# A change to a kernel

A Trainium2 kernel in Tile for eight cores. Each change is traced through the code before it is run; then its result is given, and at the end why.

## The reference

~~~python
import numpy as np
import jax
import jax.numpy as jnp
def _softmax(x, axis=-1):
    return jax.nn.softmax(x, axis=axis)
def _gelu(x):
    return jax.nn.gelu(x, approximate=True)
def _silu(x):
    return jax.nn.silu(x)
def _sigmoid(x):
    return jax.nn.sigmoid(x)
def _layernorm(x, axis=-1, eps=1e-05):
    m = jnp.mean(x, axis=axis, keepdims=True)
    v = jnp.var(x, axis=axis, keepdims=True)
    return (x - m) / jnp.sqrt(v + eps)
def _scatter_add(tgt, idx, src, axis=0):
    return tgt.at[idx].add(src)
def _segment_sum(src, seg, n):
    return jax.ops.segment_sum(src, seg, n)
kernel_name = 'mk_sandwich_d1_jaxref_r8_29403e'
def setup_float32(seed: int=0):
    np.random.seed(seed)
    _w = jnp.asarray
    def _L0_attn_setup():
        import jax, jax.numpy as jnp
        import numpy as np
        import math
        B, L, D, H = (32, 64, 512, 32)
        HD = D // H
        key = jax.random.key(0)
        ks = jax.random.split(key, 9)
        s = 1.0 / math.sqrt(D)
        return {'x': jax.random.normal(ks[0], (B, L, D), jnp.float32), 'Wq': jax.random.normal(ks[1], (D, D), jnp.float32) * s, 'bq': jax.random.normal(ks[2], (D,), jnp.float32) * s, 'Wk': jax.random.normal(ks[3], (D, D), jnp.float32) * s, 'bk': jax.random.normal(ks[4], (D,), jnp.float32) * s, 'Wv': jax.random.normal(ks[5], (D, D), jnp.float32) * s, 'bv': jax.random.normal(ks[6], (D,), jnp.float32) * s, 'Wo': jax.random.normal(ks[7], (D, D), jnp.float32) * s, 'bo': jax.random.normal(ks[8], (D,), jnp.float32) * s}
    _L0_attn_in = _L0_attn_setup()
    def _L0_ffn_setup():
        import jax, jax.numpy as jnp
        import numpy as np
        THRESH_FACTOR = 0.7
        def _bitlinear(x, w, scale):
            w_abs = jnp.abs(w)
            thr = jnp.mean(w_abs) * THRESH_FACTOR
            wq = jnp.sign(w) * (w_abs > thr).astype(w.dtype)
            w_scaled = wq * scale
            return jnp.einsum('bsd,od->bso', x, w_scaled)
        key = jax.random.key(0)
        k1, k2, k3, k4 = jax.random.split(key, 4)
        dim, hidden = (512, 2048)
        x = jax.random.normal(k1, (2, 256, dim), dtype=jnp.float32)
        gate_w = jax.random.normal(k2, (hidden, dim), dtype=jnp.float32) / np.sqrt(dim)
        up_w = jax.random.normal(k3, (hidden, dim), dtype=jnp.float32) / np.sqrt(dim)
        down_w = jax.random.normal(k4, (dim, hidden), dtype=jnp.float32) / np.sqrt(hidden)
        return {'x': x, 'gate_w': gate_w, 'gate_scale': jnp.ones((hidden, 1), jnp.float32), 'up_w': up_w, 'up_scale': jnp.ones((hidden, 1), jnp.float32), 'down_w': down_w, 'down_scale': jnp.ones((dim, 1), jnp.float32)}
    _L0_ffn_in = _L0_ffn_setup()
    _d = {'L0_attn_x': _L0_attn_in['x'], 'L0_attn_Wq': _L0_attn_in['Wq'], 'L0_attn_bq': _L0_attn_in['bq'], 'L0_attn_Wk': _L0_attn_in['Wk'], 'L0_attn_bk': _L0_attn_in['bk'], 'L0_attn_Wv': _L0_attn_in['Wv'], 'L0_attn_bv': _L0_attn_in['bv'], 'L0_attn_Wo': _L0_attn_in['Wo'], 'L0_attn_bo': _L0_attn_in['bo'], 'L0_ffn_gate_w': _L0_ffn_in['gate_w'], 'L0_ffn_gate_scale': _L0_ffn_in['gate_scale'], 'L0_ffn_up_w': _L0_ffn_in['up_w'], 'L0_ffn_up_scale': _L0_ffn_in['up_scale'], 'L0_ffn_down_w': _L0_ffn_in['down_w'], 'L0_ffn_down_scale': _L0_ffn_in['down_scale']}
    _x0 = _d['L0_attn_x']
    _d['L0_attn_x'] = jax.random.normal(jax.random.fold_in(jax.random.key(0), 1), (2, 512, 512), dtype=_x0.dtype)
    del _x0
    return _d
def reference_float32(L0_attn_x, L0_attn_Wq, L0_attn_bq, L0_attn_Wk, L0_attn_bk, L0_attn_Wv, L0_attn_bv, L0_attn_Wo, L0_attn_bo, L0_ffn_gate_w, L0_ffn_gate_scale, L0_ffn_up_w, L0_ffn_up_scale, L0_ffn_down_w, L0_ffn_down_scale):
    def _L0_attn_ref(x, Wq, bq, Wk, bk, Wv, bv, Wo, bo):
        import jax, jax.numpy as jnp
        import numpy as np
        import math
        B, L, D, H = (32, 64, 512, 32)
        HD = D // H
        b, l, d = x.shape
        h, hd = (H, HD)
        q = (x @ Wq.T + bq).reshape(b, l, h, hd).transpose(0, 2, 1, 3)
        k = (x @ Wk.T + bk).reshape(b, l, h, hd).transpose(0, 2, 1, 3)
        v = (x @ Wv.T + bv).reshape(b, l, h, hd).transpose(0, 2, 1, 3)
        scores = jnp.einsum('bhqd,bhkd->bhqk', q, k) / math.sqrt(hd)
        causal = jnp.tril(jnp.ones((l, l), bool))
        scores = jnp.where(causal, scores, -jnp.inf)
        att = jax.nn.softmax(scores, axis=-1)
        out = jnp.einsum('bhqk,bhkd->bhqd', att, v)
        out = out.transpose(0, 2, 1, 3).reshape(b, l, d)
        return out @ Wo.T + bo
    def _L0_ffn_ref(x, gate_w, gate_scale, up_w, up_scale, down_w, down_scale):
        import jax, jax.numpy as jnp
        import numpy as np
        THRESH_FACTOR = 0.7
        def _bitlinear(x, w, scale):
            w_abs = jnp.abs(w)
            thr = jnp.mean(w_abs) * THRESH_FACTOR
            wq = jnp.sign(w) * (w_abs > thr).astype(w.dtype)
            w_scaled = wq * scale
            return jnp.einsum('bsd,od->bso', x, w_scaled)
        gate = _bitlinear(x, gate_w, gate_scale)
        up = _bitlinear(x, up_w, up_scale)
        hidden = jax.nn.silu(gate) * up
        out = _bitlinear(hidden, down_w, down_scale)
        return out
    x = L0_attn_x
    x = x + _layernorm(_L0_attn_ref(_layernorm(x, axis=-1), L0_attn_Wq, L0_attn_bq, L0_attn_Wk, L0_attn_bk, L0_attn_Wv, L0_attn_bv, L0_attn_Wo, L0_attn_bo), axis=-1)
    x = x + _layernorm(_L0_ffn_ref(_layernorm(x, axis=-1), L0_ffn_gate_w, L0_ffn_gate_scale, L0_ffn_up_w, L0_ffn_up_scale, L0_ffn_down_w, L0_ffn_down_scale), axis=-1)
    return x
_drawn_inputs = setup_float32
def setup_float32(seed=0):
    import zlib
    import numpy as np
    out = dict(_drawn_inputs(seed))
    spreads = {'L0_ffn_gate_scale': (1.0, 0.2),
     'L0_ffn_up_scale': (1.0, 0.2),
     'L0_ffn_down_scale': (1.0, 0.2)}
    factors = {}
    for name, (base, spread) in spreads.items():
        noise = np.random.default_rng([zlib.crc32(name.encode()), seed]).standard_normal(out[name].shape)
        drawn = base * np.exp(spread * noise) if base else spread * noise
        out[name] = jnp.asarray(drawn.astype(out[name].dtype))
    for name, factor in factors.items():
        out[name] = (out[name] * factor).astype(out[name].dtype)
    return out
def setup_inputs():
    return {k: jnp.asarray(v).astype(jnp.bfloat16) for k, v in setup_float32(0).items()}
def reference(**inputs):
    out = reference_float32(**{k: v.astype(jnp.float32) for k, v in inputs.items()})
    return jax.tree.map(lambda v: v.astype(jnp.bfloat16), out)
~~~

## The kernel

This version passes the check below. Parts that the changes do not touch are left out, as marked.

~~~python
import concourse.bass as bass
from concourse import mybir
BF = mybir.dt.bfloat16
F32 = mybir.dt.float32
I32 = mybir.dt.int32
ET = mybir.EngineType
ALU = mybir.AluOpType
ACTF = mybir.ActivationFunctionType
AX = mybir.AxisListType
RG = [list(range(8))]
ALL = ("core_a", "core_b", "hbm")
HG = ("core_b", "hbm")
BIG = -1.0e30
SAFE = 75.0
def input_shard_spec():
    return {
        "L0_attn_x": (None, ALL, None),
        "L0_attn_Wq": (HG, None), "L0_attn_bq": (HG,),
        "L0_attn_Wk": (HG, None), "L0_attn_bk": (HG,),
        "L0_attn_Wv": (HG, None), "L0_attn_bv": (HG,),
        "L0_attn_Wo": (ALL, None),
        "L0_ffn_gate_w": (ALL, None),
        "L0_ffn_up_w": (ALL, None), "L0_ffn_up_scale": (ALL, None),
        "L0_ffn_down_w": (None, ALL),
    }
def kernel(tc, ins, outs):
    nc = tc.nc
    out = outs[0]
    V, A, T, G, S = nc.vector, nc.scalar, nc.tensor, nc.gpsimd, nc.sync
# ... lines 30 to 36 left out
    ):
        man = tc.manual_schedule(engines={ET.Pool, ET.SP, ET.PE, ET.Activation, ET.DVE})
        man.__enter__()
        x = sb.tile([128, 512], BF, name="x")
        S.dma_start(out=x[:], in_=ins["L0_attn_x"].rearrange("b t d -> (b t) d"))
        A.preload_act_table_set("natural_log_exp_and_others")
        wqkv = sb.tile([128, 3, 512], BF, name="wqkv")
        for i, n in enumerate(("Wk", "Wq", "Wv")):
            S.dma_start(out=wqkv[:, i, :], in_=ins["L0_attn_" + n][:, :])
        gw = sb.tile([128, 2, 512], BF, name="gw")
        S.dma_start(out=gw[:], in_=ins["L0_ffn_gate_w"].rearrange("(t p) d -> p t d", p=128))
        uw = sb.tile([128, 2, 512], BF, name="uw")
        S.dma_start(out=uw[:], in_=ins["L0_ffn_up_w"].rearrange("(t p) d -> p t d", p=128))
        dw = sb.tile([128, 4, 256], BF, name="dw")
        S.dma_start(out=dw[:], in_=ins["L0_ffn_down_w"].rearrange("(t p) d -> p t d", p=128))
        vecs = cp.tile([128, 1], BF, name="vecs")
        with nc.allow_non_contiguous_dma("small vector"):
            S.dma_start(out=vecs[:, 0:1], in_=ins["L0_attn_bq"].rearrange("(p o) -> p o", o=1))
        bvr = cp.tile([1, 4, 128], BF, name="bvr")
        S.dma_start(out=bvr[:], in_=ins["L0_attn_bv"].rearrange("(o r d) -> o r d", o=1, r=1).broadcast_to([1, 4, 128]))
        wo = sb.tile([64, 512], BF, name="wo")
        S.dma_start(out=wo[:], in_=ins["L0_attn_Wo"][:, :])
        gsr = cp.tile([16, 128], BF, name="gsr")
        S.dma_start(out=gsr[:], in_=ins["L0_ffn_gate_scale"].rearrange("(r p) o -> r (p o)", p=128))
        usb = cp.tile([128, 2], BF, name="usb")
        with nc.allow_non_contiguous_dma("small vector"):
            S.dma_start(out=usb[:], in_=ins["L0_ffn_up_scale"].rearrange("(t p) o -> p (t o)", p=128))
        scd = cp.tile([128, 512], BF, name="scd")
        S.dma_start(out=scd[:], in_=ins["L0_ffn_down_scale"].rearrange("h o -> (o h)").partition_broadcast(128))
        bor = cp.tile([1, 512], BF, name="bor")
        S.dma_start(out=bor[:], in_=ins["L0_attn_bo"].rearrange("(o d) -> o d", o=1))
        xh = []
        for h in range(2):
            t = sb.tile([128, 256], BF, name="xh%d" % h)
# ... lines 71 to 74 left out
        idn = cp.tile([128, 128], BF, name="idn")
# ... lines 76 to 78 left out
        maskq = cp.tile([128, 128], BF, name="maskq")
# ... lines 80 to 82 left out
        maskk = cp.tile([128, 128], BF, name="maskk")
# ... lines 84 to 86 left out
        epst = cp.tile([128, 1], F32, name="epst")
        V.memset(epst[:], 1e-5)
        nhalf = cp.tile([128, 1], F32, name="nhalf")
        V.memset(nhalf[:], -0.5)
        onesf = cp.tile([128, 128], F32, name="onesf")
        V.memset(onesf[:], 1.0 / (2048 * 512))
        ones = cp.tile([128, 128], BF, name="ones")
        V.memset(ones[:], 1.0)
        sl = sb.tile([128, 2, 2, 256], BF, name="sl")
        V.memset(sl[:], 0.0)
        dpat = cp.tile([128, 2, 32], BF, name="dpat")
# ... lines 98 to 100 left out
        vz = sb.tile([128, 4, 4, 2, 32], BF, name="vz")
        V.memset(vz[:], 0.0)
        xg = sb.tile([128, 4, 8, 64], BF, name="xg")
        ms_all = sb.tile([128, 8, 3], F32, name="ms_all")
        og = [sb.tile([128, 8, 32], BF, name="og%d" % h) for h in range(2)]
        wgu = [[sb.tile([128, 8, 4, 128], BF, name="wgu%d%d" % (t, g)) for g in range(2)] for t in range(2)]
        wdn = [sb.tile([128, 8, 512], BF, name="wdn%d" % t) for t in range(2)]
        wot = sb.tile([128, 8, 4, 64], BF, name="wot")
        fin = [sb.tile([128, 8, 256], BF, name="fin%d" % h) for h in range(2)]
# ... lines 110 to 113 left out
        sem = list(cc.sems)
        def gather(dst, src):
            n = dst
            nd = len(src.shape) - 1
            ax = " ".join("abc"[:nd])
            s = sem.pop()
            if nd > 1:
                dst = dst.rearrange("p r %s -> p r (%s)" % (ax, ax))
                src = src.rearrange("p %s -> p (%s)" % (ax, ax))
            cc.remote_dma_broadcast_einops(dst, src, remote_sem=s, repeat="R p f -> S p R f")
            cc.wait_inc(s, 16, acquire=[n])
        dm = cp.tile([128, 2, 8, 64], BF, name="dm")
# ... lines 126 to 130 left out
        mvx, xc = [], []
        def residual_moments():
            for h in range(2):
                m = sb.tile([128, 2], F32, name="mvx%d" % h)
                for b in range(2):
                    for d in range(2):
                        r = 64 * d + 32 * b
                        G.tensor_copy(out=m[r:r + 32, :], in_=mv1[64 * b + 32 * h:64 * b + 32 * h + 32, :])
                G.tensor_scalar(out=m[:, 1:2], in0=m[:, 1:2], scalar1=1e-5, scalar2=None, op0=ALU.add)
                mvx.append(m)
        def residual(h):
            c = sb.tile([128, 256], F32, name="xc%d" % h)
            G.tensor_scalar(out=c[:], in0=xh[h][:], scalar1=mvx[h][:, 0:1], scalar2=None, op0=ALU.subtract)
            xc.append(c)
        def stats(src, nm):
            st = wk.tile([src.shape[0], 6], F32, name=nm + "st")
            V.bn_stats(out=st[:], in_=src)
            mv = sb.tile([src.shape[0], 2], F32, name=nm + "mv")
            V.bn_aggr(out=mv[:], in_=st[:])
            return mv
        mv = stats(x[:], "l1")
        pm = cp.tile([128, 2], F32, name="pm")
        V.reduce_sum(out=pm[:], in_=idn[:].rearrange("p (j a d) -> p a j d", j=4, a=2), axis=AX.XY)
        pmq = cp.tile([128, 2], F32, name="pmq")
        V.tensor_scalar(out=pmq[:], in0=pm[:], scalar1=0.25, scalar2=None, op0=ALU.mult)
        hself = cp.tile([128, 8], F32, name="hself")
        V.reduce_sum(out=hself[:], in_=idn[:].rearrange("p (h d) -> p h d", h=8), axis=AX.X)
        hsel = cp.tile([128, 8], BF, name="hsel")
        V.tensor_copy(out=hsel[:], in_=hself[:])
        lnv = wk.tile([128, 1], F32, name="lnv")
        A.activation(out=lnv[:], in_=mv[:, 1:2], func=ACTF.Ln, bias=epst[:])
        rs1 = wk.tile([128, 1], F32, name="rs1")
        A.activation(out=rs1[:], in_=lnv[:], func=ACTF.Exp, scale=-0.5)
        xn = sb.tile([128, 512], BF, name="xn")
        V.tensor_scalar(out=xn[:], in0=x[:], scalar1=mv[:, 0:1], scalar2=rs1[:], op0=ALU.subtract, op1=ALU.mult)
        wT = sb.tile([128, 3, 4, 128], BF, name="wT")
        def w_transpose(i, cpy):
            tq = ps_m.tile([128, 4, 128], BF, name="tq", tag="m")
            for k in range(4):
                T.transpose(tq[:, k, :], wqkv[:, i, 128 * k:128 * k + 128], idn[:])
            cpy(out=wT[:, i, :, :], in_=tq[:])
        def warm(n, w=512):
            wm = ps_m.tile([128, 512], F32, name="wm", tag="m")
            for _ in range(n):
                T.matmul(wm[:, 0:w], lhsT=idn[:], rhs=wT[:, 0].rearrange("p k c -> p (k c)")[:, 0:w],
                         start=True, stop=True)
        w_transpose(0, A.copy)
        xnt = sb.tile([128, 8, 4, 64], BF, name="xnt")
        tps = [ps_s.tile([128, 3 if i == 0 else 1, 128], BF, name="tp%d" % i, tag="s") for i in range(2)]
# ... lines 180 to 190 left out
        msum = sb.tile([128, 3], F32, name="msum")
        for i, w in enumerate((gw, uw)):
            junk = wk.tile([128, 1024], BF, name="junk")
            A.activation(out=junk[:], in_=w[:].rearrange("p a b -> p (a b)"), func=ACTF.Abs,
                         accum_out=msum[:, i:i + 1])
        V.tensor_reduce(out=msum[:, 2:3], in_=dw[:].rearrange("p a b -> p (a b)"), axis=AX.X, op=ALU.add,
                        apply_absolute_value=True)
        gather(ms_all[:], msum[:])
        w_transpose(1, A.copy)
        w_transpose(2, V.tensor_copy)
        raw = [sb.tile([128, 2, 4, 128], BF, name="raw%d" % t) for t in range(3)]
        def raw_gu(t, cpy):
            tr = ps_s.tile([128, 2, 4, 128], BF, name="tr", tag="s")
            for g, w in enumerate((gw, uw)):
                for k in range(4):
                    T.transpose(tr[:, g, k, :], w[:, t, 128 * k:128 * k + 128], idn[:])
            cpy(out=raw[t][:], in_=tr[:])
        raw_gu(0, V.tensor_copy)
        raw_gu(1, V.tensor_copy)
        wot_s = sb.tile([128, 4, 64], BF, name="wot_s")
        tw = ps_m.tile([128, 4, 64], BF, name="tw", tag="m")
        for k in range(4):
            T.transpose(tw[:, k, :], wo[:, 128 * k:128 * k + 128], idn[0:64, 0:64])
        A.copy(out=wot_s[:], in_=tw[:])
        gather(wot[:], wot_s[:])
        residual(0)
        bqf = cp.tile([128, 1], F32, name="bqf")
        V.tensor_copy(out=bqf[:], in_=vecs[:])
        bqm = cp.tile([128, 1], F32, name="bqm")
        V.tensor_tensor(out=bqm[:], in0=bqf[:], in1=pmq[:, 1:2], op=ALU.mult)
        usf = cp.tile([128, 2], F32, name="usf")
        V.tensor_copy(out=usf[:], in_=usb[:])
        pms = ps_s.tile([128, 24], F32, name="pms", tag="s")
        T.matmul(pms[:], lhsT=onesf[:], rhs=ms_all[:].rearrange("p r c -> p (r c)"), start=True, stop=True)
        tg = ps_m.tile([128, 16], BF, name="tg", tag="m")
        T.transpose(tg[:], gsr[:], idn[0:16, 0:16])
        gsc = cp.tile([128, 16], F32, name="gsc")
        A.copy(out=gsc[:], in_=tg[:])
        mean = sb.tile([128, 3], F32, name="mean")
        V.reduce_sum(out=mean[:], in_=pms[:].rearrange("p (r c) -> p c r", r=8), axis=AX.X)
        thr = sb.tile([128, 2, 3], F32, name="thr")
        for s_ in range(2):
            V.tensor_scalar(out=thr[:, s_, :], in0=mean[:], scalar1=(0.7 if s_ == 0 else -0.7), scalar2=None,
                            op0=ALU.mult)
        def ternary_ops(t, i):
            dst = sb.tile([128, 512], BF, name="tern%d%d" % (t, i))
            src = (raw[t][:, i] if i < 2 else raw[2][:, t]).rearrange("p k c -> p (k c)")
            gt = sb.tile([128, 512], BF, name="gt%d%d" % (t, i))
            lt = sb.tile([128, 512], BF, name="lt%d%d" % (t, i))
            hi, lo = thr[:, 0, i:i + 1], thr[:, 1, i:i + 1]
            if i < 2:
                return dst, [
                    lambda: V.tensor_scalar(out=gt[:], in0=src, scalar1=hi, scalar2=None, op0=ALU.is_gt),
                    lambda: V.tensor_scalar(out=lt[:], in0=src, scalar1=lo, scalar2=None, op0=ALU.is_lt),
                    lambda: V.tensor_tensor(out=dst[:], in0=gt[:], in1=lt[:], op=ALU.subtract)]
            us = usf[:, t:t + 1]
            return dst, [
                lambda: V.tensor_scalar(out=gt[:], in0=src, scalar1=hi, scalar2=us, op0=ALU.is_gt, op1=ALU.mult),
                lambda: V.tensor_scalar(out=lt[:], in0=src, scalar1=lo, scalar2=us, op0=ALU.is_lt, op1=ALU.mult),
                lambda: V.tensor_tensor(out=gt[:], in0=gt[:], in1=lt[:], op=ALU.subtract),
                lambda: V.tensor_tensor(out=dst[:], in0=gt[:], in1=scd[:], op=ALU.mult)]
        w_c00, ops00 = ternary_ops(0, 0)
        ops00[0]()
        qz = sb.tile([128, 2, 512], BF, name="qz")
        kT = sb.tile([128, 512], BF, name="kT")
        sq = sb.tile([128, 2, 512], BF, name="sq")
        sk = sb.tile([128, 512], BF, name="sk")
        pk = [ps_o.tile([128, 256], F32, name="pk%d" % i, tag="po%d" % i) for i in range(2)]
        pq = [ps_m.tile([128, 256], F32, name="pq%d" % i, tag="m") for i in range(2)]
        def k_proj(i):
            for k in range(4):
                T.matmul(pk[i][:], lhsT=wT[:, 0, k, :], rhs=xg[:, k, 4 * i:4 * i + 4, :].rearrange("p r t -> p (r t)"),
                         start=(k == 0), stop=(k == 3))
        def q_proj(i):
            for k in range(4):
                T.matmul(pq[i][:], lhsT=wT[:, 1, k, :],
                         rhs=xg[:, k, :, 32 * i:32 * i + 32], start=(k == 0), stop=(k == 3))
        def q_evac(i, a):
            V.tensor_scalar(out=qz[:, a, 256 * i:256 * i + 256], in0=pq[i][:], scalar1=bqf[:],
                            scalar2=pmq[:, a:a + 1], op0=ALU.add, op1=ALU.mult)
# ... lines 271 to 273 left out
        q_evac(0, 0)
        A.copy(out=kT[:, 0:256], in_=pk[0][:])
        A.activation(out=qz[:, 1, 0:256], in_=pq[0][:], func=ACTF.Identity, scale=pmq[:, 1:2], bias=bqm[:])
        ops00[1]()
        ops00[2]()
        gather(wgu[0][0][:].rearrange("p r k c -> p r (k c)"), w_c00[:])
        V.tensor_copy(out=kT[:, 256:512], in_=pk[1][:])
        G.tensor_tensor(out=sk[:], in0=kT[:], in1=kT[:], op=ALU.mult)
        def segs(u):
            if u < 2:
                return [(u, 0, 0), (u, 1, 256)]
            return [(a, kb, 256 * a + 128 * (kb - 2)) for a in range(2) for kb in (2, 3)]
        po = [None, None]
        units = [(h, jp, u) for h in range(2) for jp in range(2) for u in range(3)]
        sps, pts = {}, {}
        def s_unit(i):
            h, jp, u = units[i]
            ps = ps_s.tile([128, 2, 512], F32, name="ps", tag="s")
            for (a, kb, o) in segs(u):
                n = 256 - 64 * kb
                for jj in range(2):
                    g = slice(32 * (2 * jp + jj), 32 * (2 * jp + jj) + 32)
                    T.matmul(ps[:, jj, o:o + n], lhsT=kT[g, 128 * kb:128 * kb + 128],
                             rhs=qz[g, a, 256 * h + 64 * kb:256 * h + 256], start=True, stop=True,
                             tile_position=(g.start, 0))
            sps[i] = ps
        def e_unit(i):
            h, jp, u = units[i]
            ps = sps.pop(i)
            pt = wk.tile([128, 2, 512], BF, name="pt", bufs=8)
            if u < 2:
                A.activation(out=pt[:, :, 0:448], in_=ps[:, :, 0:448], func=ACTF.Exp)
            else:
                A.activation(out=pt[:].rearrange("p j (g c) -> p j g c", c=256)[:, :, :, 0:192],
                             in_=ps[:].rearrange("p j (g c) -> p j g c", c=256)[:, :, :, 0:192], func=ACTF.Exp)
            pts[i] = pt
        def d_unit(i):
            h, jp, u = units[i]
            pt = pts[i]
            if u < 2:
                blk = pt[:].rearrange("p j (g c) -> p (j g) c", c=256)[:, :, 0:64]
            else:
                blk = pt[:].rearrange("p j (g c) -> p (j g) c", c=128)[:, :, 0:64]
            (G if u < 2 else V).tensor_tensor(out=blk, in0=blk, in1=dm[:, h, 0:blk.shape[1], :], op=ALU.mult)
        def pv_unit(i):
            h, jp, u = units[i]
            pt = pts.pop(i)
            if jp == 0 and u == 0:
                po[h] = ps_o.tile([128, 2, 256], F32, name="po%d" % h)
                if h == 1:
                    T.matmul(po[h][:].rearrange("p a q -> p (a q)"), lhsT=idn[:],
                             rhs=sl[:, h].rearrange("p a q -> p (a q)"), start=True, stop=False,
                             skip_group_check=True)
            for (a, kb, o) in segs(u):
                n = 256 - 64 * kb
                for jj in range(2):
                    last = (u == 2 and a == 1 and kb == 3)
                    first = (h == 0 and u == 0 and kb == 0)
                    c0 = 64 * jp + 32 * jj
                    c1 = 64 * (1 - jp) + 32 * jj
                    T.matmul(po[h][c0:c0 + 32, 0, 64 * kb:256], lhsT=vz[:, kb, 2 * jp + jj, a, :],
                             rhs=pt[:, jj, o:o + n], start=first, stop=last, tile_position=(0, c0),
                             skip_group_check=True)
                    T.matmul(po[h][c1:c1 + 32, 1, 64 * kb:256], lhsT=dpat[:, a, :],
                             rhs=pt[:, jj, o:o + n], start=first, stop=last, tile_position=(0, c1),
                             skip_group_check=True)
        def normalise(h):
            lnd = wk.tile([128, 256], F32, name="lnd")
            A.activation(out=lnd[:], in_=po[h][:, 1, :], func=ACTF.Ln)
            rec = wk.tile([128, 256], F32, name="rec")
            A.activation(out=rec[:], in_=lnd[:], func=ACTF.Exp, scale=-1.0)
            ot = sb.tile([128, 256], BF, name="ot%d" % h)
            for i in range(2):
                r0, r1 = 64 * i, 64 * (1 - i)
                V.tensor_tensor(out=ot[r0:r0 + 64, :], in0=po[h][r0:r0 + 64, 0, :], in1=rec[r1:r1 + 64, :],
                                op=ALU.mult)
            s = sem.pop()
            cc.remote_dma_broadcast_einops(og[h][:], ot[:].rearrange("p (s t) -> p s t", s=8), remote_sem=s,
                                           rearrange="R p S f -> S p R f")
            cc.wait_inc(s, 16, acquire=[og[h][:]])
        def proj_mm(h):
            pp = ps_o.tile([128, 512], F32, name="pp%d" % h, tag="po%d" % h)
            for k in (-1, 0, 1, 2, 3):
                for d in range(2):
                    for b in range(2):
                        r = 64 * d + 32 * b
                        if k < 0:
                            lhsT, rhs = ones[0:1, 0:32], bor[:, 256 * d:256 * d + 256]
                        else:
                            lhsT, rhs = og[h][:, 4 * b + k, :], wot[:, 4 * d:4 * d + 4, k, :]
                        T.matmul(pp[r:r + 32, 0:256], lhsT=lhsT, rhs=rhs, start=(k < 0), stop=(k == 3),
                                 tile_position=(0, r), skip_group_check=True)
            return pp
        def moments(pp, nm, cov=None):
            n = 6 if cov is None else 7
            st = sb.tile([128, 2, 8], F32, name=nm + "st")
            V.bn_stats(out=st[:, 0, 0:6], in_=pp[:, 0:256])
            if cov is not None:
                junk = wk.tile([128, 256], BF, name="cvj")
                V.scalar_tensor_tensor(out=junk[:], in0=pp[:, 0:256], scalar=2.0 / 512, in1=cov, op0=ALU.mult,
                                       op1=ALU.mult, accum_out=st[:, 0, 6:7])
            for i in range(2):
                V.tensor_copy(out=st[64 * i:64 * i + 64, 1, 0:n], in_=st[64 - 64 * i:128 - 64 * i, 0, 0:n])
            mm = sb.tile([128, 4], F32, name=nm + "mm")
            V.bn_aggr(out=mm[:, 0:2], in_=st[:, :, 0:6])
            V.tensor_scalar(out=mm[:, 3:4], in0=mm[:, 1:2], scalar1=1e-5, scalar2=None, op0=ALU.add)
            if cov is not None:
                V.tensor_tensor(out=mm[:, 2:3], in0=st[:, 0, 6:7], in1=st[:, 1, 6:7], op=ALU.add)
            rs = sb.tile([128, 1], F32, name=nm + "rs")
            G.tensor_tensor(out=rs[:], in0=mm[:, 3:4], in1=nhalf[:], op=ALU.pow)
            return mm, rs
        def ln23(h, pp, mm, rs2):
            t = sb.tile([128, 5], F32, name="l3t%d" % h)
            V.scalar_tensor_tensor(out=t[:, 0:1], in0=rs2[:], scalar=mm[:, 1:2], in1=mm[:, 2:3], op0=ALU.mult,
                                   op1=ALU.add)
            V.scalar_tensor_tensor(out=t[:, 2:3], in0=t[:, 0:1], scalar=rs2[:], in1=mvx[h][:, 1:2], op0=ALU.mult,
                                   op1=ALU.add)
            rs3 = sb.tile([128, 1], F32, name="rs3%d" % h)
            G.tensor_tensor(out=rs3[:], in0=t[:, 2:3], in1=nhalf[:], op=ALU.pow)
            V.tensor_tensor(out=t[:, 3:4], in0=mm[:, 0:1], in1=rs2[:], op=ALU.mult)
            x1c = sb.tile([128, 256], F32, name="x1c%d" % h)
            V.scalar_tensor_tensor(out=x1c[:], in0=pp[:, 0:256], scalar=rs2[:], in1=xc[h][:], op0=ALU.mult,
                                   op1=ALU.add)
            G.tensor_tensor(out=t[:, 4:5], in0=mvx[h][:, 0:1], in1=t[:, 3:4], op=ALU.subtract)
            xn2 = sb.tile([128, 256], BF, name="xn2%d" % h)
            V.tensor_scalar(out=xn2[:], in0=x1c[:], scalar1=t[:, 3:4], scalar2=rs3[:], op0=ALU.subtract, op1=ALU.mult)
            return x1c, xn2, t[:, 4:5]
        def ln3_t(h, xn2):
            xT = sb.tile([128, 4, 64], BF, name="xT%d" % h)
            t2 = ps_m.tile([128, 2, 128], BF, name="t2", tag="m")
            for k in range(2):
                T.transpose(t2[:, k, :], xn2[:, 128 * k:128 * k + 128], idn[:])
            V.tensor_copy(out=xT[:].rearrange("p (d k) t -> p d k t", d=2),
                          in_=t2[:].rearrange("p k (d t) -> p d k t", d=2))
            return xT
        def x1_wide(h, x1c, bias):
            x1w = sb.tile([128, 256], F32, name="x1w%d" % h)
            A.activation(out=x1w[:], in_=x1c[:], func=ACTF.Identity, bias=bias)
            return x1w
        hid = [sb.tile([128, 16, 64], BF, name="hid%d" % h) for h in range(2)]
        SUB = ((0, 4), (4, 4), (8, 4), (12, 2), (14, 2))
        def up_mm(h, xT, u):
            m0, n = SUB[u]
            pg = ps_s.tile([128, 2, 512], F32, name="pg", tag="s")
            for g in range(2):
                for i in range(n):
                    t, r = (m0 + i) // 8, (m0 + i) % 8
                    for k in range(4):
                        T.matmul(pg[:, g, 64 * i:64 * i + 64], lhsT=wgu[t][g][:, r, k, :],
                                 rhs=xT[:, k, :], start=(k == 0), stop=(k == 3))
            return pg
        def up_act(h, pg, u):
            m0, n = SUB[u]
            sg = wk.tile([128, 256], F32, name="sg")
            for i in range(n):
                m = 2 * ((m0 + i) % 8) + (m0 + i) // 8
                A.activation(out=sg[:, 64 * i:64 * i + 64], in_=pg[:, 0, 64 * i:64 * i + 64], func=ACTF.Silu,
                             scale=gsc[:, m:m + 1])
            V.tensor_tensor(out=hid[h][:, m0:m0 + n, :].rearrange("p a b -> p (a b)"),
                            in0=pg[:, 1, 0:64 * n], in1=sg[:, 0:64 * n], op=ALU.mult)
        def down_mm(h):
            pd = ps_m.tile([128, 512], F32, name="pd", tag="m")
            for m in range(16):
                for d in range(2):
                    T.matmul(pd[64 * d:64 * d + 64, 0:256], lhsT=hid[h][:, m, :],
                             rhs=wdn[m // 8][:, m % 8, 256 * d:256 * d + 256],
                             start=(m == 0), stop=(m == 15), tile_position=(0, 64 * d), skip_group_check=True)
            return pd
        def finish(h, pd, x1w, mm, rs):
            y = wk.tile([128, 256], F32, name="y")
            V.tensor_scalar(out=y[:], in0=pd[:, 0:256], scalar1=mm[:, 0:1], scalar2=None, op0=ALU.subtract)
            yo = sb.tile([128, 256], BF, name="yo%d" % h)
            V.scalar_tensor_tensor(out=yo[:], in0=y[:], scalar=rs[:], in1=x1w[:], op0=ALU.mult, op1=ALU.add)
            gather(fin[h][:], yo[:])
        PRE = 6
        s_unit(0)
        e_unit(0)
        d_unit(0)
        V.tensor_tensor(out=sq[:, :, 0:256], in0=qz[:, :, 0:256], in1=qz[:, :, 0:256], op=ALU.mult)
        q_proj(1)
        s_unit(1)
        e_unit(1)
        d_unit(1)
        pv = ps_o.tile([128, 4, 128], F32, name="pv", tag="po0")
        T.matmul(pv[:].rearrange("p t c -> p (t c)"), lhsT=ones[0:1, :], rhs=bvr[:].rearrange("p r d -> p (r d)"),
                 start=True, stop=False, skip_group_check=True)
        def v_proj(t):
            for k in range(4):
                T.matmul(pv[:, t, :], lhsT=xg[:, k, 2 * t:2 * t + 2, :].rearrange("p r t -> p (r t)"),
                         rhs=wT[:, 2, k, :], start=False, stop=(k == 3), skip_group_check=True)
        pn = ps_o.tile([128, 2, 4, 8], F32, name="pn", tag="po1")
        def q_norms(ts):
            for t in ts:
                for a in range(2):
                    T.matmul(pn[:, 0, t, :], lhsT=sq[:, a, 128 * t:128 * t + 128], rhs=hsel[:], start=(a == 0),
                             stop=(a == 1))
        for a in range(2):
            q_evac(1, a)
        V.tensor_tensor(out=sq[:, :, 256:512], in0=qz[:, :, 256:512], in1=qz[:, :, 256:512], op=ALU.mult)
        v_proj(0)
        s_unit(2)
        e_unit(2)
        v_proj(1)
        v_proj(2)
        s_unit(3)
        e_unit(3)
        v_proj(3)
        q_norms((0, 1))
        for t in range(4):
            T.matmul(pn[:, 1, t, :], lhsT=sk[:, 128 * t:128 * t + 128], rhs=hsel[:], start=True, stop=True)
        q_norms((2, 3))
        warm(2, 256)
        todo = []
        dst = {}
        for (t, i) in ((0, 1), (1, 0), (1, 1), (0, 2), (1, 2)):
            w, ops = ternary_ops(t, i)
            out_ = (wgu[t][i][:].rearrange("p r k c -> p r (k c)") if i < 2 else wdn[t][:])
            dst[(t, i)] = (out_, w[:])
            todo += ops
        def dve(n):
            for _ in range(min(n, len(todo))):
                todo.pop(0)()
        dve(2)
        nmx = sb.tile([128, 2], BF, name="nmx")
        V.tensor_reduce(out=nmx[:], in_=pn[:].rearrange("p i t h -> p i (t h)"), axis=AX.X, op=ALU.max)
        pb = ps_m.tile([1, 2, 128], BF, name="pb", tag="m")
        for i in range(2):
            T.transpose(pb[:, i, :], nmx[:, i:i + 1], idn[:])
        s_unit(4)
        e_unit(4)
        dve(1)
        gather(*dst[(0, 1)])
        bmx = sb.tile([1, 2], F32, name="bmx")
        V.tensor_reduce(out=bmx[:], in_=pb[:], axis=AX.X, op=ALU.max)
        def v_evac(a):
            V.tensor_copy(out=vz[:, :, :, a, 16 * a:16 * a + 16],
                          in_=pv[:].rearrange("p t (j a d) -> p t j a d", j=4, a=2)[:, :, :, a, :])
        v_evac(0)
        flag = sb.tile([1, 1], I32, name="flag")
        V.tensor_scalar(out=flag[:], in0=bmx[:, 0:1], scalar1=bmx[:, 1:2], scalar2=0.98 * SAFE * SAFE,
                        op0=ALU.mult, op1=ALU.is_gt)
        v_evac(1)
        residual(1)
        d_unit(3)
        d_unit(4)
        d_unit(2)
        pv_unit(0)
        s_unit(5)
        e_unit(5)
        pv_unit(1)
        warm(1)
        s_unit(6)
        pv_unit(2)
        pv_unit(3)
        warm(1)
        s_unit(7)
        fv = nc.values_load(flag[0:1, 0:1], engines=[ET.PE, ET.Activation, ET.DVE], min_val=0, max_val=1,
                            skip_runtime_bounds_check_because="flag is 0 or 1 by construction")
        slow_sem = tc.alloc_semaphore("slow")
        with tc.If(fv > 0):
            slow_attention(nc, tc, slow_sem, sb, ps_o, ps_m, (sps[PRE], sps[PRE + 1]), list(pts.values()),
                           po[0], idn, qz, kT, vz, dpat, sl, maskq, maskk)
        d_unit(5)
        for i in range(PRE, 12):
            e_unit(i)
            if i == 10:
                pv_unit(9)
                pp0 = proj_mm(0)
                m0 = moments(pp0, "l20", xc[0][:])
                warm(2)
            d_unit(i)
            if i + 2 < 12:
                s_unit(i + 2)
            for j in {6: (4, 5), 7: (6,), 10: ()}.get(i, (i - 1,)):
                pv_unit(j)
            if i == 6:
                trd = ps_m.tile([128, 2, 4, 128], BF, name="trd", tag="m")
                for t in range(2):
                    for d in range(4):
                        T.transpose(trd[:, t, d, :], dw[:, d, 128 * t:128 * t + 128], idn[:])
            if i == 7:
                normalise(0)
                V.tensor_copy(out=raw[2][:], in_=trd[:])
                gather(*dst[(1, 0)])
            dve(3 if i < 10 else 0)
            if i == 8:
                gather(*dst[(1, 1)])
            if i == 9:
                gather(*dst[(0, 2)])
            if i < 9:
                warm(1, 256)
        dve(9)
        pv_unit(11)
        x1c0, xn20, b0 = ln23(0, pp0, *m0)
        normalise(1)
        gather(*dst[(1, 2)])
        A.preload_act_table(ACTF.Silu)
        warm(3)
        xT0 = ln3_t(0, xn20)
        pg = up_mm(0, xT0, 0)
        pgn = up_mm(0, xT0, 1)
        up_act(0, pg, 0)
        pp1 = proj_mm(1)
        m1 = moments(pp1, "l21", xc[1][:])
        pg, pgn = pgn, up_mm(0, xT0, 2)
        up_act(0, pg, 1)
        x1c1, xn21, b1 = ln23(1, pp1, *m1)
        for u in range(2, 5):
            pg, pgn = pgn, (up_mm(0, xT0, u + 1) if u < 4 else None)
            up_act(0, pg, u)
            if u == 3:
# ... lines 585 to 588 left out
        x1w1 = x1_wide(1, x1c1, b1)
        md0 = moments(pd0, "l40")
        for u in range(5):
            pgn = up_mm(1, xT1, u + 1) if u < 4 else None
            up_act(1, pg, u)
            pg = pgn
            if u == 1:
                finish(0, pd0, x1w0, *md0)
        pd1 = down_mm(1)
        finish(1, pd1, x1w1, *moments(pd1, "l41"))
        cc_ctx.__exit__(None, None, None)
        for h in range(2):
            for d in range(2):
                for b in range(2):
                    (S if b == 0 or h == 0 else A).dma_start(
                        out=out[b].rearrange("(r h t) (e f) -> e h t r f", h=2, t=32, e=2)[d, h],
                        in_=fin[h][64 * d + 32 * b:64 * d + 32 * b + 32, :, :])
        man.__exit__(None, None, None)
def slow_attention(nc, tc, sem, sb, ps_o, ps_m, ss, pts, po0, idn, qz, kT, vz, dpat, sl, maskq, maskk):
    V, A, T = nc.vector, nc.scalar, nc.tensor
    qn = sb.tile([128, 2, 512], BF, name="qn")
    kn = sb.tile([128, 2, 512], BF, name="kn")
    vd = sb.tile([128, 4, 4, 2, 64], BF, name="vd")
    e = sb.tile([128, 2], F32, name="e")
    ne = sb.tile([128, 2], F32, name="ne")
    mpad = sb.tile([128, 128], BF, name="mpad")
    spt = sb.tile([128, 2, 2, 512], BF, name="spt")
    rec = sb.tile([128, 512], F32, name="srec")
    tm = ps_m.tile([128, 128], BF, name="tm", tag="m")
    pb = [ps_o.tile([128, 512], F32, name="pslow", tag="po1")] * 2
    count = [0]
    def step(eng, *fs):
        if count[0]:
            eng.wait_ge(sem, count[0])
        for f in fs:
            last = f()
        last.then_inc(sem, 1)
        count[0] += 1
    done = {}
    with tc.tile_critical(name="slow", done=done):
        for h in range(2):
            step(V, lambda: V.tensor_copy(
                out=qn[:].rearrange("p a (r h t) -> p a r h t", r=8, h=2)[:, :, :, h, :],
                in_=qz[:, :, 256 * h:256 * h + 256].rearrange("p a (r t) -> p a r t", r=8)))
        for a in range(2):
            step(V, lambda: V.reduce_sum(out=e[:, a:a + 1], axis=AX.X,
                                         in_=idn[:].rearrange("p (j c) -> p c j", j=4)[:, 16 - 16 * a, :]))
        step(V, lambda: V.tensor_scalar(out=ne[:], in0=e[:], scalar1=-1.0, scalar2=1.0, op0=ALU.mult, op1=ALU.add))
        for a in range(2):
            step(V, lambda: V.tensor_scalar(out=kn[:, a, :], in0=kT[:], scalar1=ne[:, a:a + 1], scalar2=e[:, a:a + 1],
                                            op0=ALU.mult, op1=ALU.add))
            step(V, lambda: V.tensor_copy(out=vd[:, :, :, a, 0:32], in_=vz[:, :, :, a, :]))
            for kb in range(4):
                step(V, lambda: V.tensor_copy(out=vd[:, kb, :, a, 32:64],
                                              in_=dpat[:, a:a + 1, :].broadcast_to([128, 4, 32])))
        step(V, lambda: V.memset(mpad[:], 0.0))
        for qt in range(4):
            w = 128 * (qt + 1)
            for jp in range(2):
                step(T, *[lambda a=a, jj=jj: T.matmul(
                    ss[jj][:, a, 0:w], lhsT=qn[64 * jp + 32 * jj:64 * jp + 32 * jj + 32, a, 128 * qt:128 * qt + 128],
                    rhs=kT[64 * jp + 32 * jj:64 * jp + 32 * jj + 32, 0:w], start=True, stop=True,
                    tile_position=(64 * jp + 32 * jj, 0)) for a in range(2) for jj in range(2)])
                for jj in range(2):
                    for a in range(2):
                        step(V, lambda: V.tensor_tensor(out=ss[jj][:, a, w - 128:w], in0=ss[jj][:, a, w - 128:w],
                                                        in1=maskq[:], op=ALU.add))
                        c = 32 * (2 * jp + jj) + 16 * (1 - a)
                        step(V, lambda: V.tensor_reduce(out=mpad[:, c:c + 1], in_=ss[jj][:, a, 0:w], axis=AX.X,
                                                        op=ALU.max, negate=True))
            step(T, lambda: T.transpose(tm[:], mpad[:], idn[:]))
            for a in range(2):
                step(V, lambda: V.scalar_tensor_tensor(
                    out=qn[:, a, 128 * qt:128 * qt + 128], in0=tm[:], scalar=e[:, a:a + 1],
                    in1=qn[:, a, 128 * qt:128 * qt + 128], op0=ALU.mult, op1=ALU.add))
        for jp in range(2):
            for kb in range(4):
                n = 512 - 128 * kb
                q = slice(128 * kb, 512)
                step(T, *[lambda a=a, jj=jj: T.matmul(
                    ss[a][:, jj, 0:n], lhsT=kn[64 * jp + 32 * jj:64 * jp + 32 * jj + 32, a, 128 * kb:128 * kb + 128],
                    rhs=qn[64 * jp + 32 * jj:64 * jp + 32 * jj + 32, a, q], start=True, stop=True,
                    tile_position=(64 * jp + 32 * jj, 0)) for a in range(2) for jj in range(2)])
                for a in range(2):
                    for jj in range(2):
                        step(V, lambda: V.tensor_tensor(out=ss[a][:, jj, 0:128], in0=ss[a][:, jj, 0:128],
                                                        in1=maskk[:], op=ALU.add))
                    step(A, lambda: A.activation(out=spt[:, a, :, 0:n], in_=ss[a][:, :, 0:n], func=ACTF.Exp))
                step(T, *[lambda a=a, jj=jj: T.matmul(
                    pb[jp][64 * jj:64 * jj + 64, q], lhsT=vd[:, kb, 2 * jp + jj, a, :], rhs=spt[:, a, jj, 0:n],
                    start=(kb == 0 and a == 0), stop=(kb == 3 and a == 1), tile_position=(0, 64 * jj),
                    skip_group_check=True) for a in range(2) for jj in range(2)])
            for jj in range(2):
                step(V, lambda: V.reciprocal(out=rec[64 * jj + 32:64 * jj + 64, :],
                                             in_=pb[jp][64 * jj + 32:64 * jj + 64, :]))
                for h in range(2):
                    step(V, lambda: V.tensor_tensor(
                        out=sl[64 * jp + 32 * jj:64 * jp + 32 * jj + 32, h, 0, :].rearrange("p (r t) -> p r t", r=8),
                        in0=pb[jp][64 * jj:64 * jj + 32, :].rearrange("p (r h t) -> p r h t", r=8, h=2)[:, :, h, :],
                        in1=rec[64 * jj + 32:64 * jj + 64, :].rearrange("p (r h t) -> p r h t", r=8, h=2)[:, :, h, :],
                        op=ALU.mult))
        for t in (*ss, *pts):
            step(V, lambda: V.memset(t[:], 0.0))
        step(V, lambda: V.memset(sl[:, :, 1, :], 1.0))
        step(T, lambda: T.matmul(po0[:].rearrange("p a q -> p (a q)"), lhsT=idn[:],
                                 rhs=sl[:, 0].rearrange("p a q -> p (a q)"), start=True, stop=False,
                                 skip_group_check=True))
        step(V, lambda: V.memset(qz[:], 0.0))
        step(V, lambda: V.memset(vz[:], 0.0))
        step(V, lambda: V.memset(dpat[:], 0.0))
        done[(sem, count[0])] = [t[:] for t in [qn, kn, vd, e, ne, mpad, spt, rec, tm, qz, vz, dpat, sl, kT, idn,
                                                maskq, maskk, *ss, *pts, po0, pb[0]]]
~~~

## The check

Each version is built for the chip and then run in the instruction-level simulator with its race detector on. The run must end, and the outputs must be finite and agree with the reference within bounds. A version can fail by a data race, a semaphore race, a deadlock, NaN or inf, wrong values, a read of memory that it has not written, or a refusal by the build. The simulator fills memory that was never written with NaN and refuses most reads of bytes that still belong to an earlier tile. Tile gives a tile its slot at its first write; tiles of one tag take their slots in the order in which the code first writes them, while other ready work may be reordered; a deadlock over slots is found when the kernel is built. The race detector takes semaphore waits and drains, with what follows from them, as order. Queue order serves between TensorE's matmuls and transposes, except in the row-tile case below; on another engine it does not order a compute instruction's write after an earlier compute instruction's read, whatever the distance. It also counts as data races, when nothing orders them, two engines on one PSUM bank and 32-partition quadrant, reads included; two matmuls from different row tiles of one tiling mode into one bank and quadrant; and two Pool instructions in which different Q7 cores both read or both write the same 16 partitions, the cores being counted from each operand's start partition. A wait on an engine's compute instruction covers its earlier compute instructions. Most reads of SBUF or PSUM bytes last written under another tensor's name are refused, padding included.

## Change 1, to the kernel above

~~~diff
--- before.py
+++ after.py
@@ -474,15 +474,15 @@
         s_unit(2)
         e_unit(2)
         v_proj(1)
-        v_proj(2)
         s_unit(3)
         e_unit(3)
-        v_proj(3)
         q_norms((0, 1))
         for t in range(4):
             T.matmul(pn[:, 1, t, :], lhsT=sk[:, 128 * t:128 * t + 128], rhs=hsel[:], start=True, stop=True)
         q_norms((2, 3))
-        warm(2, 256)
+        v_proj(2)
+        s_unit(4)
+        e_unit(4)
         todo = []
         dst = {}
         for (t, i) in ((0, 1), (1, 0), (1, 1), (0, 2), (1, 2)):
@@ -499,8 +499,10 @@
         pb = ps_m.tile([1, 2, 128], BF, name="pb", tag="m")
         for i in range(2):
             T.transpose(pb[:, i, :], nmx[:, i:i + 1], idn[:])
-        s_unit(4)
-        e_unit(4)
+        v_proj(3)
+        s_unit(5)
+        e_unit(5)
+        warm(2)
         dve(1)
         gather(*dst[(0, 1)])
         bmx = sb.tile([1, 2], F32, name="bmx")
@@ -510,59 +512,53 @@
                           in_=pv[:].rearrange("p t (j a d) -> p t j a d", j=4, a=2)[:, :, :, a, :])
         v_evac(0)
         flag = sb.tile([1, 1], I32, name="flag")
-        V.tensor_scalar(out=flag[:], in0=bmx[:, 0:1], scalar1=bmx[:, 1:2], scalar2=0.98 * SAFE * SAFE,
+        V.tensor_scalar(out=flag[:], in0=bmx[:, 0:1], scalar1=bmx[:, 1:2], scalar2=0.0,
                         op0=ALU.mult, op1=ALU.is_gt)
         v_evac(1)
-        residual(1)
         d_unit(3)
         d_unit(4)
         d_unit(2)
+        residual(1)
+        s_unit(6)
+        warm(1)
         pv_unit(0)
-        s_unit(5)
-        e_unit(5)
-        pv_unit(1)
-        warm(1)
-        s_unit(6)
-        pv_unit(2)
-        pv_unit(3)
-        warm(1)
-        s_unit(7)
         fv = nc.values_load(flag[0:1, 0:1], engines=[ET.PE, ET.Activation, ET.DVE], min_val=0, max_val=1,
                             skip_runtime_bounds_check_because="flag is 0 or 1 by construction")
         slow_sem = tc.alloc_semaphore("slow")
         with tc.If(fv > 0):
-            slow_attention(nc, tc, slow_sem, sb, ps_o, ps_m, (sps[PRE], sps[PRE + 1]), list(pts.values()),
+            slow_attention(nc, tc, slow_sem, sb, ps_o, ps_m, sps[PRE], list(pts.values()),
                            po[0], idn, qz, kT, vz, dpat, sl, maskq, maskk)
         d_unit(5)
         for i in range(PRE, 12):
             e_unit(i)
-            if i == 10:
-                pv_unit(9)
-                pp0 = proj_mm(0)
-                m0 = moments(pp0, "l20", xc[0][:])
-                warm(2)
             d_unit(i)
-            if i + 2 < 12:
-                s_unit(i + 2)
-            for j in {6: (4, 5), 7: (6,), 10: ()}.get(i, (i - 1,)):
-                pv_unit(j)
             if i == 6:
+                s_unit(7)
+                pv_unit(1)
+            if i == 8:
                 trd = ps_m.tile([128, 2, 4, 128], BF, name="trd", tag="m")
                 for t in range(2):
                     for d in range(4):
                         T.transpose(trd[:, t, d, :], dw[:, d, 128 * t:128 * t + 128], idn[:])
-            if i == 7:
+                V.tensor_copy(out=raw[2][:], in_=trd[:])
+            if i + 2 < 12:
+                s_unit(i + 2)
+            for j in {6: (2, 3), 7: (4, 5), 8: (6, 7)}.get(i, (i - 1,)):
+                if i == 11:
+                    pp0 = proj_mm(0)
+                pv_unit(j)
+            if i == 8:
                 normalise(0)
-                V.tensor_copy(out=raw[2][:], in_=trd[:])
+                gather(*dst[(1, 1)])
+            dve(3 if i < 10 else 0)
+            if i == 6:
                 gather(*dst[(1, 0)])
-            dve(3 if i < 10 else 0)
-            if i == 8:
-                gather(*dst[(1, 1)])
-            if i == 9:
-                gather(*dst[(0, 2)])
-            if i < 9:
-                warm(1, 256)
+            if i < 11:
+                warm(1, 512 if i > 8 else 256)
+        gather(*dst[(0, 2)])
+        m0 = moments(pp0, "l20", xc[0][:])
         dve(9)
+        warm(2)
         pv_unit(11)
         x1c0, xn20, b0 = ln23(0, pp0, *m0)
         normalise(1)
@@ -645,16 +641,16 @@
         for qt in range(4):
             w = 128 * (qt + 1)
             for jp in range(2):
-                step(T, *[lambda a=a, jj=jj: T.matmul(
-                    ss[jj][:, a, 0:w], lhsT=qn[64 * jp + 32 * jj:64 * jp + 32 * jj + 32, a, 128 * qt:128 * qt + 128],
-                    rhs=kT[64 * jp + 32 * jj:64 * jp + 32 * jj + 32, 0:w], start=True, stop=True,
-                    tile_position=(64 * jp + 32 * jj, 0)) for a in range(2) for jj in range(2)])
                 for jj in range(2):
+                    step(T, *[lambda a=a: T.matmul(
+                        ss[:, a, 0:w], lhsT=qn[64 * jp + 32 * jj:64 * jp + 32 * jj + 32, a, 128 * qt:128 * qt + 128],
+                        rhs=kT[64 * jp + 32 * jj:64 * jp + 32 * jj + 32, 0:w], start=True, stop=True,
+                        tile_position=(64 * jp + 32 * jj, 0)) for a in range(2)])
                     for a in range(2):
-                        step(V, lambda: V.tensor_tensor(out=ss[jj][:, a, w - 128:w], in0=ss[jj][:, a, w - 128:w],
+                        step(V, lambda: V.tensor_tensor(out=ss[:, a, w - 128:w], in0=ss[:, a, w - 128:w],
                                                         in1=maskq[:], op=ALU.add))
                         c = 32 * (2 * jp + jj) + 16 * (1 - a)
-                        step(V, lambda: V.tensor_reduce(out=mpad[:, c:c + 1], in_=ss[jj][:, a, 0:w], axis=AX.X,
+                        step(V, lambda: V.tensor_reduce(out=mpad[:, c:c + 1], in_=ss[:, a, 0:w], axis=AX.X,
                                                         op=ALU.max, negate=True))
             step(T, lambda: T.transpose(tm[:], mpad[:], idn[:]))
             for a in range(2):
@@ -665,15 +661,15 @@
             for kb in range(4):
                 n = 512 - 128 * kb
                 q = slice(128 * kb, 512)
-                step(T, *[lambda a=a, jj=jj: T.matmul(
-                    ss[a][:, jj, 0:n], lhsT=kn[64 * jp + 32 * jj:64 * jp + 32 * jj + 32, a, 128 * kb:128 * kb + 128],
-                    rhs=qn[64 * jp + 32 * jj:64 * jp + 32 * jj + 32, a, q], start=True, stop=True,
-                    tile_position=(64 * jp + 32 * jj, 0)) for a in range(2) for jj in range(2)])
                 for a in range(2):
+                    step(T, *[lambda jj=jj: T.matmul(
+                        ss[:, jj, 0:n], lhsT=kn[64 * jp + 32 * jj:64 * jp + 32 * jj + 32, a, 128 * kb:128 * kb + 128],
+                        rhs=qn[64 * jp + 32 * jj:64 * jp + 32 * jj + 32, a, q], start=True, stop=True,
+                        tile_position=(64 * jp + 32 * jj, 0)) for jj in range(2)])
                     for jj in range(2):
-                        step(V, lambda: V.tensor_tensor(out=ss[a][:, jj, 0:128], in0=ss[a][:, jj, 0:128],
+                        step(V, lambda: V.tensor_tensor(out=ss[:, jj, 0:128], in0=ss[:, jj, 0:128],
                                                         in1=maskk[:], op=ALU.add))
-                    step(A, lambda: A.activation(out=spt[:, a, :, 0:n], in_=ss[a][:, :, 0:n], func=ACTF.Exp))
+                    step(A, lambda: A.activation(out=spt[:, a, :, 0:n], in_=ss[:, :, 0:n], func=ACTF.Exp))
                 step(T, *[lambda a=a, jj=jj: T.matmul(
                     pb[jp][64 * jj:64 * jj + 64, q], lhsT=vd[:, kb, 2 * jp + jj, a, :], rhs=spt[:, a, jj, 0:n],
                     start=(kb == 0 and a == 0), stop=(kb == 3 and a == 1), tile_position=(0, 64 * jj),
@@ -687,7 +683,7 @@
                         in0=pb[jp][64 * jj:64 * jj + 32, :].rearrange("p (r h t) -> p r h t", r=8, h=2)[:, :, h, :],
                         in1=rec[64 * jj + 32:64 * jj + 64, :].rearrange("p (r h t) -> p r h t", r=8, h=2)[:, :, h, :],
                         op=ALU.mult))
-        for t in (*ss, *pts):
+        for t in (ss, *pts):
             step(V, lambda: V.memset(t[:], 0.0))
         step(V, lambda: V.memset(sl[:, :, 1, :], 1.0))
         step(T, lambda: T.matmul(po0[:].rearrange("p a q -> p (a q)"), lhsT=idn[:],
@@ -697,4 +693,4 @@
         step(V, lambda: V.memset(vz[:], 0.0))
         step(V, lambda: V.memset(dpat[:], 0.0))
         done[(sem, count[0])] = [t[:] for t in [qn, kn, vd, e, ne, mpad, spt, rec, tm, qz, vz, dpat, sl, kT, idn,
-                                                maskq, maskk, *ss, *pts, po0, pb[0]]]
+                                                maskq, maskk, ss, *pts, po0, pb[0]]]
~~~

### Trace

1. The hunks, in order.
 - Hunk 1: `v_proj(2)` and `v_proj(3)` move later (tile `pv`, tag `po0`). `warm(2, 256)` goes, and `s_unit(4)`/`e_unit(4)` move up (tag `s`, `pt`).
 - Hunk 2: `v_proj(3)`, `s_unit(5)`, `e_unit(5)` and `warm(2)` follow the `pb` transposes (tag `m`).
 - Hunk 3: the flag threshold becomes `scalar2=0.0`. Only `pv_unit(0)` and `s_unit(6)` remain before the `If`. `slow_attention` gets one score tile `sps[PRE]`. The unit loop is rescheduled: `pv_unit(1..3)`, `trd`, `raw[2]`, `normalise(0)`, gathers and `proj_mm(0)`.
 - Hunks 4 and 5: the slow path's scores use one `ss` tile `[128, 2, 512]`, with planes `a` or `jj`.
 - Hunks 6 and 7: the zeroing loop and the `done` list use `ss`.

2. Tag `s` traffic. Each `ps` tile is 2 x 512 fp32, two banks. The written order is s3, e3, s4, e4, s5, e5, s6, then the `If`, e6, s7, s8, e7, s9, e8, and so on. Only s6 is unread at the `If`, and at most two score tiles are ever open: s7 and s8 open after e6. The old code also kept two open (s6 and s7). The pool's size is in an omitted line, but the number of live tiles does not rise. Closed by `ps = sps.pop(i)` preceding each further pair.

3. Tag `m` traffic. The order is pq0, pq1, pb, wm (from `warm(2)`), then wm (from `warm(1)`). Could `warm(2)` overwrite `pb` before `bmx` reads it? With two slots, pb follows pq0 and wm follows pq1, which both `q_evac(1, a)` calls have read. The next wm needs either the first wm's matmuls finished or `pb` released by `V.tensor_reduce(out=bmx[:], in_=pb[:], ...)`. That read depends on the transposes and on DVE work that waits for nothing after `warm(1)`. No cycle.

4. `pv` bits. The bias matmul has `start=True` over the bank, and all `v_proj` calls use `start=False`. `v_proj(3)` still precedes `v_evac(0)`, and `pn` lies under tag `po1`, another bank. The moved calls keep the sum intact.

5. `pt` slots, `bufs=8`. Before the loop units 0 to 5 exist; e6 makes seven and e7 eight. e8 reuses unit 0's slot, already read by `pv_unit(0)`. Closed.

6. Ternary ops: 3+3+3+4+4 = 17. `dve(2)` and `dve(1)` finish (0,1). i=6 finishes (1,0) and then gathers it. i=7 finishes (1,1), gathered at i=8. At i=8 `V.tensor_copy(out=raw[2][:], in_=trd[:])` comes before `dve(3)`, whose ops are the first to read `raw[2]`. i=9 finishes (0,2) and does two ops of (1,2); `gather(*dst[(0, 2)])` comes after the loop. `dve(9)` performs the last two before `gather(*dst[(1, 2)])`. Every source is written first.

7. Flag. `op0=ALU.mult, op1=ALU.is_gt` with 0.0: `bmx` holds maxima of sums of squares of q and k projections. For these random inputs both are positive, so the flag is 1 on every core and the slow branch always runs. That branch is meant to give a right, max-subtracted softmax, so its correctness now decides the result.

8. Slow scores. In the first part, two matmuls per step go to planes a=0 and a=1 from one row tile. In the second, jj=0 and jj=1 come from different row tiles but go to different planes, and one plane is 512 fp32 = 2 KiB = one bank. Is `ss` overwritten at a=1 while the Exp of a=0 still reads? `step` does `eng.wait_ge(sem, count[0])` before each step and increments on the last instruction, so Activation's Exp is complete before the next TensorE step. `spt[:, a]` keeps both halves. Closed.

9. State left by the branch. `ss` and the tiles in `pts` (units 1 to 5) become 0, and `qz`, `vz`, `dpat` become 0. `po0` receives `idn` x `sl[:, 0]` with `start=True`: plane 0 holds the normalised output and plane 1 holds 1.0. Later units must only add zeros to this. Does any later unit write with `start=True`?

10. `pv_unit` has `first = (h == 0 and u == 0 and kb == 0)`. Unit list: 0=(0,0,0), 1=(0,0,1), 2=(0,0,2), 3=(0,1,0), 4=(0,1,1), 5=(0,1,2). `first` holds for units 0 and 3. In the old order `pv_unit(3)` stood before the `If`. Now the loop runs it at i=6 through `{6: (2, 3), ...}`, after the branch.

11. `pv_unit(3)` by hand: jp=1, a=0, kb=0, n=256. For jj=0, c0=64 and c1=0; for jj=1, c0=96 and c1=32. The first matmul writes `po[0][64:96, 0, 0:256]` with `start=True`, weights `vz` = 0. The second writes `po[0][0:32, 1, 0:256]` with `start=True`, weights `dpat` = 0. jj=1 does the same to rows 96:128 and 32:64. The Trainium skill's PSUM page states that `first_mm` overwrites the output elements instead of adding. So plane 0 of rows 64..127 loses heads of jp=1, and plane 1 of rows 0..63 changes from 1.0 to 0. The kb=1 part and units 4 and 5 add zeros only, since all weights are zero.

12. Could that region be restored? For h=0 only `step(T, lambda: T.matmul(po0[:]...` inserts `sl`; the insertion inside `pv_unit` is guarded by `if h == 1`. Units 1 and 2 add zeros before. Nothing restores it.

13. `normalise(0)` at i=8: `lnd = Ln(po[0][:, 1, :])` is Ln(0) on rows 0..63, mathematically -inf, and `rec = Exp(-lnd)` is +inf. The ScalarE page gives Exp(+Inf) = +Inf. Then for i=1, `ot[64:128] = po[0][64:128, 0] * rec[0:64]` = 0 x inf = NaN. `ot` is broadcast into `og[0]`, enters `proj_mm(0)` and reaches the output. Were Ln(0) finite, the values would still be wrong.

14. Remaining places. `po[1]` opens at `pv_unit(6)` (i=8) with the identity matmul and `first` false, so h=1 is sound. `proj_mm(0)` at i=11 takes tag `po0` after `normalise(0)` has read `po[0]`, and its moments read a bank other than the one `pv_unit(11)` writes. `pslow` takes `po1` after `nmx` has read `pn`. `d_unit(5)` multiplies zeros. No race or missing tile appears earlier.

15. Weighing. The certain fault is `pv_unit(3)` restarting the accumulation after the forced slow branch, on every schedule. It first shows in `normalise(0)` as inf and then NaN; finite wrong values would follow only if Ln(0) were clamped. Builds, slots and ordering close in steps 2 to 8, though pool sizes are omitted. The forecast is non-finite values. Forcing the branch looks like a test of the slow path, which is still meant to give the right result.

Verdict before the run: it produces NaN or inf (chance of passing: 4 in 100).

### Result

The version produced NaN or inf.

~~~text
concourse.bass_interp.WorkerFailure: Worker process crashed during simulation: 1 (exit code 1), 2 (exit code 1), 3 (exit code 1), 4 (exit code 1), 5 (exit code 1), 6 (exit code 1), 7 (exit code 1), 8 (exit code 1)
Worker 1 raised bass_rust.NonfiniteError: dt.float32@po0_489_set+256:[[512, 128], [1, 256]]_acted has 16384 nonfinite elements, 50%
(The other workers' errors are in this exception's `raised`, and on stderr.)
~~~

## Trying a fix

Steps 10 to 13 found this fault. In the message, `po0_489_set+256` is plane 1 of `po[0]`, 256 columns on 128 partitions. The 16384 nonfinite elements, 50%, are rows 0..63 times 256, exactly what `pv_unit(3)` restarts to zero before `Ln`.

~~~diff
--- before.py
+++ after.py
@@ -321,20 +321,18 @@
             if jp == 0 and u == 0:
                 po[h] = ps_o.tile([128, 2, 256], F32, name="po%d" % h)
-                if h == 1:
-                    T.matmul(po[h][:].rearrange("p a q -> p (a q)"), lhsT=idn[:],
-                             rhs=sl[:, h].rearrange("p a q -> p (a q)"), start=True, stop=False,
-                             skip_group_check=True)
+                T.matmul(po[h][:].rearrange("p a q -> p (a q)"), lhsT=idn[:],
+                         rhs=sl[:, h].rearrange("p a q -> p (a q)"), start=True, stop=False,
+                         skip_group_check=True)
             for (a, kb, o) in segs(u):
                 n = 256 - 64 * kb
                 for jj in range(2):
                     last = (u == 2 and a == 1 and kb == 3)
-                    first = (h == 0 and u == 0 and kb == 0)
                     c0 = 64 * jp + 32 * jj
                     c1 = 64 * (1 - jp) + 32 * jj
                     T.matmul(po[h][c0:c0 + 32, 0, 64 * kb:256], lhsT=vz[:, kb, 2 * jp + jj, a, :],
-                             rhs=pt[:, jj, o:o + n], start=first, stop=last, tile_position=(0, c0),
+                             rhs=pt[:, jj, o:o + n], start=False, stop=last, tile_position=(0, c0),
                              skip_group_check=True)
                     T.matmul(po[h][c1:c1 + 32, 1, 64 * kb:256], lhsT=dpat[:, a, :],
-                             rhs=pt[:, jj, o:o + n], start=first, stop=last, tile_position=(0, c1),
+                             rhs=pt[:, jj, o:o + n], start=False, stop=last, tile_position=(0, c1),
                              skip_group_check=True)
         def normalise(h):
~~~

`po[0]` now opens like `po[1]`: the identity times `sl`, still zero at `pv_unit(0)`, sets every bit in the bank. After the branch rewrites it, units 1 to 5 only add zeros, so plane 1 stays 1.0. No tile or slot is added; one new read of `sl` precedes the branch's writes, as reads of `qz` do. The main risk is a hidden fault in the forced slow path or later schedule, which the crash cut off. Chance of passing: 84 in 100.

The patched version passed the check.

The pass confirms that, with the flag still forced, the slow branch's result survives units 1 to 5 and the outputs agree with the reference; it was not run on a chip. The patch cures the fault and keeps the schedule and the forced branch. It gives up one thing: half 0 now opens with an extra 512-column matmul. With the flag at 0, this opening was not run.

## Why change 1 failed

The deciding rule is on the Trainium skill's PSUM page: a matmul with `first_mm` overwrites its outputs, whatever its weights, while one without it adds where the bits are set. Zeroed `vz` and `dpat` therefore protect `po[0]` only from matmuls with `start=False`.

In the original kernel `pv_unit(3)`, the last half-0 unit with `start=True`, preceded the `If`. A chip would be harmed too, by the same rule: plane 0 of rows 64:128 is lost, whatever Ln returns for 0 (not run).

The trace in hindsight. Steps 10 and 11 decided it, and step 13 named the right activation and rows. Step 3's "With two slots" was a guess, since the pool sizes are left out. The failing run shows that Ln(0) is non-finite in the simulator; step 13's later half, 0 x inf to NaN in `ot`, was never reached. The patched version's pass bears out steps 8 and 14 for the forced branch: no second fault was hidden behind the first.

To carry over. When accumulating matmuls move across a conditional that replaces the accumulator, evaluate the `start` expression for every matmul that now runs after it, not only for the first unit. Opening the accumulator once, before the conditional, leaves the later matmuls only to add.
